# A change to a kernel

A Trainium2 kernel in Tile for eight cores. Each change is traced through the code before it is run; then its result is given, and at the end why.

## The inputs

From the reference program:

~~~python
kernel_name = 'mk_adj_preln_d2_adj_512_ff51d0'
_drawn_inputs = setup_float32
def setup_float32(seed: int = 0):
    np.random.seed(seed)
    _w = jnp.asarray
    def _rec_inputs():
        import jax
        import jax.numpy as jnp
        _gk = jax.random.key(0)
        x = -0.000125 + 0.9999 * jax.random.normal(jax.random.fold_in(_gk, 1), (16, 1024, 512), jnp.float32)
        _a = jax.random.bernoulli(jax.random.fold_in(_gk, 2), 0.03125, (1024, 1024))
        _af = _a.astype(jnp.float32)
        adj = _af
        return x, adj
    x, adj = _rec_inputs()
    def _L0_gnn_setup():
        import jax, jax.numpy as jnp
        import numpy as np
        ALPHA = 0.2
        key = jax.random.key(0)
        k0, k1, k2, k3 = jax.random.split(key, 4)
        B, N, C, F = (64, 1024, 512, 512)
        x = jax.random.normal(k0, (B, N, C), dtype=jnp.float32)
        W = jax.random.normal(k1, (C, F), dtype=jnp.float32) * (1.414 / np.sqrt(C + F))
        a = jax.random.normal(k2, (2 * F, 1), dtype=jnp.float32) * (1.414 / np.sqrt(2 * F + 1))
        beta = jnp.ones((1,), dtype=jnp.float32)
        mask = (jax.random.uniform(k3, (N, N)) < 0.3).astype(jnp.float32)
        return {'x': x, 'W': W, 'a': a, 'beta': beta, 'mask': mask}
    _L0_gnn_all = _L0_gnn_setup()
    _L0_gnn_in = {k: v for k, v in _L0_gnn_all.items() if k in ('W', 'a', 'beta', )}
    del _L0_gnn_all
    def _L1_gnn_setup():
        import jax, jax.numpy as jnp
        import numpy as np
        B, N, D, O = (8, 4096, 512, 512)
        key = jax.random.key(0)
        k1, k2, k3, k4 = jax.random.split(key, 4)
        x = jax.random.normal(k1, (B, N, D), dtype=jnp.float32)
        adj = jax.random.uniform(k2, (N, N), dtype=jnp.float32)
        weight = jax.random.normal(k3, (D, O), dtype=jnp.float32) * 0.02
        bias = jax.random.normal(k4, (O,), dtype=jnp.float32) * 0.02
        return {'x': x, 'adj': adj, 'weight': weight, 'bias': bias}
    _L1_gnn_all = _L1_gnn_setup()
    _L1_gnn_in = {k: v for k, v in _L1_gnn_all.items() if k in ('weight', 'bias', )}
    del _L1_gnn_all
    return {
        "x": x,
        "adj": adj,
        "L0_gnn_W": _L0_gnn_in["W"],
        "L0_gnn_a": _L0_gnn_in["a"],
        "L0_gnn_beta": _L0_gnn_in["beta"],
        "L1_gnn_weight": _L1_gnn_in["weight"],
        "L1_gnn_bias": _L1_gnn_in["bias"],
    }
def setup_float32(seed=0):
    import zlib
    import numpy as np
    out = dict(_drawn_inputs(seed))
    spreads = {}
    factors = {'L0_gnn_a': 8.0, 'L1_gnn_bias': 8.0}
    for name, (base, spread) in spreads.items():
        noise = np.random.default_rng([zlib.crc32(name.encode()), seed]).standard_normal(out[name].shape)
        drawn = base * np.exp(spread * noise) if base else spread * noise
        out[name] = jnp.asarray(drawn.astype(out[name].dtype))
    for name, factor in factors.items():
        out[name] = (out[name] * factor).astype(out[name].dtype)
    return out
def setup_inputs():
    return {k: jnp.asarray(v).astype(jnp.bfloat16) for k, v in setup_float32(0).items()}
~~~

## The kernel

This version passes the check below.

~~~python
import concourse.bass as bass
import concourse.tile as tile
from concourse import mybir
from concourse.libnrt import (
    PhysicalAddress,
    get_dma_mask_from_physical,
    logical_to_physical_core_id,
)
from concourse.masks import make_identity
ACT = mybir.ActivationFunctionType
ALU = mybir.AluOpType
F32 = mybir.dt.float32
BF16 = mybir.dt.bfloat16
ENG = mybir.EngineType
P = 128
NT = 8
C = 512
KC = 4
EPS = 1e-5
SLOPE = 0.2
PR = {
    "ap": ["DVE", "DVE", "DVE", "POOL", "DVE", "POOL", "DVE", "POOL"],
    "va": ([0, 1] * 4, [0, 1] * 4),
    "prep": -209,
    "tail": 196,
    "xb": (517, 501),
    "ln": -432,
    "lnd": 157,
    "s1": 211,
    "h1": 374,
    "h1d": 178,
    "adj": -1301,
    "sm1": -1045,
    "sm1d": -122,
    "att1": -420,
    "l1": (0, -106, 312, 401),
    "ev": ["DVE", "ACT", "ACT", "DVE", "DVE", "DVE", "DVE", "DVE"],
    "h0": -343,
    "lm": ([0, 1, 0, 0, 0, 0, 0, 1], [0, 1, 0, 0, 1, 1, 1, 1]),
    "ue": ([1, 0, 0, 0, 0, 0, 0, 0], [0, 0, 0, 1, 0, 0, 0, 0]),
    "he": (["ACT", "DVE", "DVE", "ACT", "ACT", "DVE", "ACT", "DVE"], ["DVE", "DVE", "ACT", "ACT", "ACT", "DVE", "ACT", "ACT"]),
}
class Token:
    def __init__(self, res):
        self.res, self.left = res, 0
class Op:
    def __init__(self, eng, dur, prio, fn, deps, acq, use, lag=0.0):
        self.lag = lag
        self.eng, self.dur, self.prio, self.fn = eng, dur, prio, fn
        self.deps = [d for d in deps if d is not None]
        self.acq, self.use = acq, use
        self.end = None
class Plan:
    LAT = 0.13
    def __init__(self, slots):
        self.free = dict(slots)
        self.ops = []
    def token(self, res):
        return Token(res)
    def add(self, eng, dur, prio, fn, deps=(), acq=(), use=(), lag=0.0):
        op = Op(eng, dur, prio, fn, deps, list(acq), list(use), lag)
        for tk in op.use:
            tk.left += 1
        self.ops.append(op)
        return op
    def order(self):
        import heapq
        users = {}
        missing = {}
        for op in self.ops:
            missing[op] = len(op.deps)
            for d in op.deps:
                users.setdefault(d, []).append(op)
        ready_at = {op: 0.0 for op in self.ops}
        engines = {op.eng: 0.0 for op in self.ops}
        waiting = {e: [] for e in engines}
        for op in self.ops:
            if missing[op] == 0:
                waiting[op.eng].append(op)
        now, events, out, seq = 0.0, [], [], 0
        pending = []
        while len(out) < len(self.ops):
            for ev in [p for p in pending if p[0] <= now + 1e-9]:
                pending.remove(ev)
                self.free[ev[1]] += 1
            for e in engines:
                if engines[e] > now + 1e-9:
                    continue
                best = None
                for op in waiting[e]:
                    if ready_at[op] > now + 1e-9 or any(self.free[t.res] <= 0 for t in op.acq):
                        continue
                    if best is None or op.prio < best.prio:
                        best = op
                if best is None:
                    continue
                waiting[e].remove(best)
                for t in best.acq:
                    self.free[t.res] -= 1
                best.start, best.end = now, now + best.dur
                engines[e] = best.end
                heapq.heappush(events, best.end)
                out.append(best)
                for t in best.use:
                    t.left -= 1
                    t.last = max(getattr(t, "last", 0.0), best.end + best.lag)
                    if t.left == 0:
                        pending.append((t.last + self.LAT, t.res))
                        heapq.heappush(events, t.last + self.LAT)
                for u in users.get(best, ()):
                    missing[u] -= 1
                    lat = best.lag + (0.07 if u.eng == e else self.LAT)
                    ready_at[u] = max(ready_at[u], best.end + lat)
                    heapq.heappush(events, best.end + lat)
                    if missing[u] == 0:
                        waiting[u.eng].append(u)
            if len(out) == len(self.ops):
                break
            nxt = None
            while events:
                t = heapq.heappop(events)
                if t > now + 1e-9:
                    nxt = t
                    break
            assert nxt is not None, "no group can start"
            now = nxt
        self.span = max(op.end for op in self.ops)
        return out
def input_shard_spec():
    return {"x": (("core_a", "core_b", "hbm"), None, None)}
def kernel(tc: tile.TileContext, ins: dict, outs: list) -> None:
    nc = tc.nc
    x, adj, w0 = ins["x"], ins["adj"], ins["L0_gnn_W"]
    avec, beta = ins["L0_gnn_a"], ins["L0_gnn_beta"]
    w1, bias = ins["L1_gnn_weight"], ins["L1_gnn_bias"]
    out = outs[0]
    groups = [list(range(8))]
    from contextlib import ExitStack
    with ExitStack() as es:
        pool = lambda name, bufs=1, **kw: es.enter_context(tc.sbuf_pool(name=name, bufs=bufs, **kw))
        const = pool("const")
        persist = pool("persist")
        arena = pool("arena")
        arena2 = pool("arena2")
        small = pool("small", 6)
        dram = es.enter_context(tc.tile_pool(name="dram", bufs=1, space=bass.MemoryType.DRAM))
        s2d = dram.tile([2 * NT, P], F32, name="s2d")
        work = pool("work", 2)
        ps = es.enter_context(tc.psum_pool(name="ps", bufs=7))
        ps_s = es.enter_context(tc.psum_pool(name="ps_s", bufs=1))
        xg = [[persist.tile([P, 2, C], BF16, name=f"x{b}_{g}") for g in range(4)] for b in range(2)]
        xt = [[xg[b][t // 2][:, t % 2, :] for t in range(NT)] for b in range(2)]
        a_sb = const.tile([P, 2, 4], BF16, name="a_sb")
        beta_b = const.tile([P, 1], BF16, name="beta_b")
        w1s = const.tile([P, KC, C], BF16, name="w1s")
        bias_b = arena.tile([P, C], BF16, name="bias_b", offset=43008)
        biasm1 = const.tile([P, C], F32, name="biasm1")
        adjT = persist.tile([P, NT, 1024], BF16, name="adjT")
        hn2 = [[persist.tile([P, C], BF16, name=f"hn2{b}_{t}") for t in range(NT)] for b in range(2)]
        hnT = [[arena.tile([P, KC, 512], BF16, name=f"hnT{b}_{g}", offset=(2 * b + g) * 4096) for g in range(2)] for b in range(2)]
        wT = arena.tile([P, KC, 4, P], BF16, name="wT", offset=16384)
        w0s = arena.tile([P, KC, C], BF16, name="w0s", offset=36864)
        adjg = [arena2.tile([P, 2, 1024], BF16, name=f"adj{g}", offset=4096 * g) for g in range(4)]
        adjs = [adjg[t // 2][:, t % 2, :] for t in range(NT)]
        h = [
            [arena.tile([P, C], BF16, name=f"h0_{t}", offset=20480 + 1024 * t) for t in range(NT)],
            [arena2.tile([P, C], BF16, name=f"h1_{t}", offset=16384 + 1024 * t) for t in range(NT)],
        ]
        s28 = [arena.tile([P, 1024], F32, name="s28_0", offset=28672), arena2.tile([P, 1024], F32, name="s28_1", offset=24576)]
        s22 = [arena.tile([P, 1024], F32, name="s22_0", offset=32768), arena2.tile([P, 1024], F32, name="s22_1", offset=28672)]
        s1 = [const.tile([P, 2, NT], F32, name=f"s1_{b}") for b in range(2)]
        ident = const.tile([P, P], BF16, name="ident")
        mv1 = [const.tile([P, NT, 2], F32, name=f"mv1_{b}") for b in range(2)]
        identb = const.tile([P, P], BF16, name="identb")
        identf = arena.tile([P, P], F32, name="identf", offset=40960)
        mhalf = const.tile([P, 8], F32, name="mhalf")
        beta_f = const.tile([P, 1], F32, name="beta_f")
        v_sb = const.tile([P, KC, 2], BF16, name="v_sb")
        v2b = arena.tile([P, KC, P], BF16, name="v2b", offset=44032)
        N_L, N_P, N_PT = 3, 3, 4
        ring = {"L": (32768, 4096, N_L), "Pm": (32768 + 4096 * N_L, 2048, N_P), "PT": (32768 + 4096 * N_L + 2048 * N_P, 2048, N_PT)}
        turns = {k: 0 for k in ring}
        def rotating(kind, shape, dt):
            base, size, n = ring[kind]
            k = turns[kind]
            turns[kind] += 1
            return arena2.tile(shape, dt, name=f"{kind}{k}", offset=base + size * (k % n))
        pl = Plan({"bk": 7, "sps": 1, "hn": 3, "L": N_L, "Pm": N_P, "PT": N_PT, "t": 2, "r": 2, "u": 2, "x1p": 5, "yT": 2, "ost": 3})
        add, token = pl.add, pl.token
        def load(at, dst, srcap, prio):
            return add("IN%d" % prio, at, 0, lambda: nc.sync.dma_start(out=dst, in_=srcap))
        loads = []
        clock = [2.0]
        def queue(dst, srcap, us):
            clock[0] += us
            loads.append((dst, srcap))
            return add("IN%d" % len(loads), clock[0], 0, None)
        ld_x = [[None] * NT, [None] * NT]
        def load_x(b, g, n):
            for k in range(n):
                srcap = x[b, (2 * g + k * 2 // n) * P : (2 * g + (k + 1) * 2 // n) * P, :].rearrange("(t p) c -> p t c", p=P)
                o = queue(xg[b][g][:, k * 2 // n : (k + 1) * 2 // n, :], srcap, 0.78 / n)
                for t in range(k * 2 // n, (k + 1) * 2 // n):
                    ld_x[b][2 * g + t] = o
        load_x(0, 0, 2)
        load_x(0, 1, 1)
        ld_w0 = queue(w0s[:], w0[:, :].rearrange("(k p) f -> p k f", p=P), 1.5)
        ld_a = queue(a_sb[:], avec[:, :].rearrange("(s p k) o -> p s (k o)", s=2, k=4), 0.05)
        load_x(0, 2, 1)
        load_x(0, 3, 1)
        ld_beta = queue(beta_b[:], beta[:].partition_broadcast(P), 0.05)
        ld_adj = []
        for g in range(4):
            o = queue(adjg[g][:], adj[2 * g * P : (2 * g + 2) * P, :].rearrange("(t p) m -> p t m", p=P), 1.55)
            ld_adj += [o, o]
        for g in range(4):
            load_x(1, g, 1)
        ld_bias = queue(bias_b[:], bias[:].partition_broadcast(P), 0.4)
        ld_w1 = queue(w1s[:], w1[:, :].rearrange("(k p) f -> p k f", p=P), 1.5)
        add("SP", clock[0] - 4.0, -2000, None)
        V = {}
        def mk_const():
            make_identity(nc, ident[:])
            nc.gpsimd.tensor_copy(identf[:], ident[:])
            nc.gpsimd.memset(mhalf[:], -0.5)
        o_const = add("POOL", 1.0, -1000, mk_const)
        o_beta = add("POOL", 0.2, -900, lambda: nc.gpsimd.tensor_copy(beta_f[:], beta_b[:]), [ld_beta])
        o_beta = add("POOL", 0.35, -900, lambda: nc.gpsimd.tensor_scalar(identb[:], ident[:], beta_f[:], 0.0, op0=ALU.mult, op1=ALU.add), [o_beta, o_const])
        o_bias = add("POOL", 1.45, 60, lambda: nc.gpsimd.tensor_scalar(biasm1[:], bias_b[:], -1.0, None, op0=ALU.add), [ld_bias])
        def prep_v():
            w0k = w0s.rearrange("p c (q k) -> p c k q", k=4)
            evs = []
            for ct in range(KC):
                tk = token("bk")
                def tr(ct=ct):
                    V["wtp", ct] = ps.tile([P, NT, P], BF16, tag="bank", name="bank")
                    for k in range(4):
                        nc.tensor.transpose(V["wtp", ct][:, k, :], w0k[:, ct, k, :], ident[:])
                o = add("PE", 0.4, -480 + ct, tr, [ld_w0, o_const], [tk], [tk])
                evs.append(add("ACT", 0.5, -480 + ct, lambda ct=ct: nc.scalar.copy(wT[:, ct], V["wtp", ct][:, 0:4, :]), [o], [], [tk]))
            tk = token("sps")
            def mmv():
                V["vps"] = ps_s.tile([P, KC, 2], F32, name="sps")
                for ct in range(KC):
                    for k in range(4):
                        nc.tensor.matmul(V["vps"][:, ct, :], lhsT=wT[:, ct, k, :], rhs=a_sb[:, :, k], start=(k == 0), stop=(k == 3))
            o = add("PE", 1.0, -470, mmv, evs + [ld_a], [tk], [tk])
            o1 = add("DVE", 0.1, -470, lambda: nc.vector.tensor_copy(v_sb[:], V["vps"][:]), [o], [], [tk])
            o2 = add("DVE", 0.4, -469, lambda: nc.vector.tensor_copy(v2b[:], v_sb[:, :, 1:2].to_broadcast([P, KC, P])), [o1])
            return o1, o2
        def stats(keys, srcs, prio, depss):
            n, key0, os_ = len(keys), keys[0], []
            for q, key in enumerate(keys):
                def f(q=q, key=key):
                    if q == 0:
                        if key0[0] == "ln1":
                            V[key0, "mvs"] = mv1[key0[1]][:, key0[2] : key0[2] + n, :]
                        else:
                            V[key0, "mvs"] = small.tile([P, n, 2], F32, name="mvs")
                    V[key, "mv"] = V[key0, "mvs"][:, q, :]
                    st = V[key, "st"] = small.tile([P, 6], F32, name="st")
                    nc.vector.bn_stats(st[:], srcs[q]())
                o = add("DVE", 0.61, prio, f, list(depss[q]) + os_[:1])
                def f2(key=key):
                    nc.vector.bn_aggr(V[key, "mv"], V[key, "st"][:])
                os_.append(add("DVE", 0.09, prio, f2, [o]))
            def f3():
                ve = V[key0, "ve"] = small.tile([P, n], F32, name="ve")
                nc.vector.tensor_scalar(ve[:], V[key0, "mvs"][:, :, 1], EPS, None, op0=ALU.add)
            o = add("DVE", 0.07, prio, f3, os_)
            def f4():
                rs = V[key0, "rss"] = small.tile([P, n], F32, name="rss")
                nc.gpsimd.tensor_tensor(rs[:], V[key0, "ve"][:], mhalf[:, 0:n], op=ALU.pow)
            o = add("POOL", 0.51, prio, f4, [o, o_const])
            def f5():
                nm = V[key0, "nms"] = small.tile([P, n], F32, name="nms")
                nc.vector.scalar_tensor_tensor(nm[:], V[key0, "mvs"][:, :, 0], -1.0, V[key0, "rss"][:], op0=ALU.mult, op1=ALU.mult)
                for q, key in enumerate(keys):
                    V[key, "rs"], V[key, "nmr"] = V[key0, "rss"][:, q : q + 1], nm[:, q : q + 1]
            return add("DVE", 0.07, prio, f5, [o])
        o_hnT = [[None] * NT, [None] * NT]
        def lh(b, t, k):
            return hnT[b][t // 4][:, k, (t % 4) * P : (t % 4 + 1) * P]
        def ln1(b, ts, prio, engs):
            keys = [("ln1", b, t) for t in ts]
            o = stats(keys, [lambda t=t: xt[b][t] for t in ts], prio, [[ld_x[b][t]] for t in ts])
            for k, t in enumerate(ts):
                ln1_tile(b, t, prio + k, engs[k], keys[k], o)
        def ln1_tile(b, t, prio, apply_eng, key, o):
            tkh = token("hn")
            def ap():
                hn = V[key, "hn"] = work.tile([P, C], BF16, name="hn", bufs=3)
                mv, rs, nm = V[key, "mv"], V[key, "rs"], V[key, "nmr"]
                if apply_eng == "ACT":
                    nc.scalar.activation(hn[:], xt[b][t], ACT.Identity, bias=nm, scale=rs)
                elif apply_eng == "POOL":
                    nc.gpsimd.tensor_scalar(hn[:], xt[b][t], rs, nm, op0=ALU.mult, op1=ALU.add)
                else:
                    nc.vector.tensor_scalar(hn[:], xt[b][t], rs, nm, op0=ALU.mult, op1=ALU.add)
            if b == 1:
                def ap():
                    hn = V[key, "hn"] = work.tile([P, C], BF16, name="hn", bufs=3)
                    nc.scalar.activation(hn[:], xt[b][t], ACT.Relu, bias=V[key, "nmr"], scale=V[key, "rs"])
                o = add("ACT", 0.72, prio, ap, [o], [tkh], [tkh])
                dst = hnT[b][t // 4][:, :, (t % 4) * P : (t % 4 + 1) * P]
                o_hnT[b][t] = add("SP", 1.16, prio, lambda: nc.sync.dma_start_transpose(out=dst, in_=V[key, "hn"][:]), [o], [], [tkh], lag=2.0)
                return
            o = add(apply_eng, {"ACT": 0.72, "POOL": 0.65, "DVE": 0.33}[apply_eng], prio, ap, [o], [tkh], [tkh])
            tk = token("bk")
            def tr():
                tp = V[key, "tp"] = ps.tile([P, NT, P], BF16, tag="bank", name="bank")
                for k in range(KC):
                    nc.tensor.transpose(tp[:, k, :], V[key, "hn"][:, k * P : (k + 1) * P], ident[:])
            o = add("PE", 0.3, prio, tr, [o, o_const], [tk], [tk, tkh])
            dst = hnT[b][t // 4][:, :, (t % 4) * P : (t % 4 + 1) * P]
            o_hnT[b][t] = add("ACT", 0.49, prio, lambda: nc.scalar.activation(dst, V[key, "tp"][:, 0:4, :], ACT.Relu), [o], [], [tk])
        def smm(b, prio, ov1, ov2):
            oo = []
            for g in range(2):
                tk = token("bk")
                def f(g=g):
                    sp = V["s2", b, g] = ps.tile([P, 512], F32, tag="bank", name="bank")
                    for k in range(KC):
                        nc.tensor.matmul(sp[:], lhsT=v2b[:, k, :], rhs=hnT[b][g][:, k, :], start=(k == 0), stop=(k == KC - 1))
                o = add("PE", 1.06, prio + g, f, o_hnT[b][4 * g : 4 * g + 4] + [ov2], [tk], [tk])
                oo.append(add("ACT", 0.5, prio + g, lambda g=g: nc.scalar.mul(s22[b][:, g * 512 : (g + 1) * 512], V["s2", b, g][:], SLOPE), [o], [], [tk]))
                oo.append(add("DVE", 0.6, prio + g, lambda g=g: nc.vector.tensor_scalar(s28[b][:, g * 512 : (g + 1) * 512], V["s2", b, g][:], 1.0 - SLOPE, None, op0=ALU.mult), [o], [], [tk]))
            oo += scol(b, prio + 2, ov1, 1)[1]
            return oo
        def scol(b, prio, ov1, n):
            tk, o = token("sps"), []
            for t in range(NT):
                def f(t=t):
                    if t == 0:
                        V["s1", b] = ps_s.tile([P, NT, 2], F32, name="sps")
                    for k in range(KC):
                        nc.tensor.matmul(V["s1", b][:, t, 0:n], lhsT=lh(b, t, k), rhs=v_sb[:, k, 0:n], start=(k == 0), stop=(k == KC - 1))
                o.append(add("PE", 0.25, prio, f, [o_hnT[b][t], ov1] + o[:1], [tk] if t == 0 else [], [tk]))
            o1 = add("DVE", 0.08, prio, lambda: nc.vector.tensor_copy(s1[b][:, 0], V["s1", b][:, :, 0]), o, [], [tk])
            o2 = add("DVE", 0.08, prio, lambda: nc.vector.tensor_scalar(s1[b][:, 1], V["s1", b][:, :, 0], SLOPE, None, op0=ALU.mult), o, [], [tk])
            if n == 1:
                return o, [o1, o2]
            def f():
                V["s2c"] = arena.tile([P, 2, NT], F32, name="s2c", offset=41984)
                nc.vector.tensor_scalar(V["s2c"][:, 0], V["s1", b][:, :, 1], 1.0 - SLOPE, None, op0=ALU.mult)
            o3 = add("DVE", 0.08, prio, f, o, [], [tk])
            o4 = add("DVE", 0.08, prio, lambda: nc.vector.tensor_scalar(V["s2c"][:, 1], V["s1", b][:, :, 1], SLOPE, None, op0=ALU.mult), [o3], [], [tk])
            return [o3, o4], [o1, o2]
        def smm_dram(b, prio, ov1):
            o, oo = scol(b, prio, ov1, 2)
            tk = token("bk")
            def f():
                V["s2t"] = ps.tile([2 * NT, P], F32, tag="bank", name="bank")
                nc.tensor.transpose(V["s2t"][:], V["s2c"].rearrange("p a t -> p (a t)"), identf[:])
            o = add("PE", 0.3, prio, f, o + [o_const], [tk], [tk])
            def f():
                V["s2r"] = arena.tile([2 * NT, P], F32, name="s2r", offset=41472)
                nc.scalar.copy(V["s2r"][:], V["s2t"][:])
            o = add("ACT", 0.2, prio, f, [o], [], [tk])
            o = add("SP", 0.38, prio, lambda: nc.sync.dma_start(out=s2d[:], in_=V["s2r"][:]), [o], lag=1.8)
            row = s2d[:, :].rearrange("(a t) p -> a (t p)", a=2)
            o_a = add("SP", 0.38, prio, lambda: nc.sync.dma_start(out=s28[b][:], in_=row[0].partition_broadcast(P)), [o], lag=3.0)
            o_b = add("SP", 0.38, prio, lambda: nc.sync.dma_start(out=s22[b][:], in_=row[1].partition_broadcast(P)), [o], lag=4.2)
            return oo + [o_a, o_b]
        o_h = [[None] * NT, [None] * NT]
        def hmm(b, t, prio, eng):
            tk = token("bk")
            def f():
                hp = V["hp", b, t] = ps.tile([P, C], F32, tag="bank", name="bank")
                for k in range(KC):
                    nc.tensor.matmul(hp[:], lhsT=lh(b, t, k), rhs=w0s[:, k, :], start=(k == 0), stop=(k == KC - 1))
            o = add("PE", 1.06, prio, f, [o_hnT[b][t], ld_w0], [tk], [tk])
            cp = nc.scalar.copy if eng == "ACT" else nc.vector.tensor_copy
            o_h[b][t] = add(eng, 0.5 if eng == "ACT" else 0.61, prio, lambda: cp(h[b][t][:], V["hp", b, t][:]), [o], [], [tk])
        def sm(b, i, prio, o_s, ev_eng):
            tkL, tkP, tkT, tkt = token("L"), token("Pm"), token("PT"), token("bk")
            if PR["lm"][b][i] == 1:
                def f():
                    L = V["L", b, i] = rotating("L", [P, 1024], F32)
                    nc.vector.tensor_scalar(L[:], s28[b][:], s1[b][:, 0, i : i + 1], s1[b][:, 1, i : i + 1], op0=ALU.add, op1=ALU.max)
                o = add("DVE", 0.72, prio + PR["prep"], f, o_s, [tkL], [tkL])
                o = add("POOL", 2.3, prio, lambda: nc.gpsimd.tensor_tensor(V["L", b, i][:], V["L", b, i][:], s22[b][:], op=ALU.add), [o])
            else:
                def f():
                    L = V["L", b, i] = rotating("L", [P, 1024], F32)
                    if PR["lm"][b][i] == 2:
                        nc.scalar.activation(L[:], s28[b][:], ACT.Identity, bias=s1[b][:, 0, i : i + 1])
                    else:
                        nc.gpsimd.tensor_scalar(L[:], s28[b][:], 1.0, s1[b][:, 0, i : i + 1], op0=ALU.mult, op1=ALU.add)
                if PR["lm"][b][i] == 2:
                    o = add("ACT", 1.05, prio + PR["prep"], f, o_s, [tkL], [tkL])
                else:
                    o = add("POOL", 1.12, prio + PR["prep"], f, o_s, [tkL], [tkL])
                def f():
                    L = V["L", b, i]
                    nc.vector.scalar_tensor_tensor(L[:], L[:], s1[b][:, 1, i : i + 1], s22[b][:], op0=ALU.max, op1=ALU.add)
                o = add("DVE", 1.2, prio, f, [o])
            def f():
                L = V["L", b, i]
                m = V["m", b, i] = small.tile([P, 1], F32, name="m")
                nc.vector.tensor_tensor_reduce(L[:], L[:], adjs[i], 1.0, -3.0e38, ALU.mult, ALU.max, m[:])
            o = add("DVE", 1.15, prio, f, [o, ld_adj[i]])
            def f():
                nm = V["nm", b, i] = small.tile([P, 1], F32, name="nm")
                nc.vector.tensor_scalar(nm[:], V["m", b, i][:], -1.0, None, op0=ALU.mult)
            o = add("DVE", 0.07, prio - 5, f, [o])
            def f():
                Pm = V["Pm", b, i] = rotating("Pm", [P, 1024], BF16)
                Z = V["Z", b, i] = small.tile([P, 1], F32, name="Z")
                nc.scalar.activation(Pm[:], V["L", b, i][:], ACT.Exp, bias=V["nm", b, i][:], accum_out=Z[:])
            o_e = add("ACT", 1.14, prio, f, [o], [tkP], [tkL, tkP])
            def f():
                blk = V["Pm", b, i][:, i * P : (i + 1) * P]
                nc.vector.scalar_tensor_tensor(blk, identb[:], V["Z", b, i][:], blk, op0=ALU.mult, op1=ALU.add)
            o_d = add("DVE", 0.27, prio - 5, f, [o_e, o_beta])
            def f():
                rz = V["rz", b, i] = small.tile([P, 1], F32, name="rz", bufs=10)
                nc.vector.reciprocal(rz[:], V["Z", b, i][:])
            o_rz = add("DVE", 0.08, prio - 4, f, [o_e])
            if ev_eng == "SP":
                def f():
                    PT = V["PT", b, i] = rotating("PT", [P, NT, P], BF16)
                    nc.sync.dma_start_transpose(out=PT[:], in_=V["Pm", b, i][:])
                return add("SP", 1.18, prio - 5, f, [o_d], [tkT], [tkP, tkT], lag=2.0), o_rz, tkT
            def f():
                tp = V["tp", b, i] = ps.tile([P, NT, P], BF16, tag="bank", name="bank")
                for j in range(NT):
                    nc.tensor.transpose(tp[:, j, :], V["Pm", b, i][:, j * P : (j + 1) * P], ident[:])
            o = add("PE", 0.55, prio - 5, f, [o_d, o_const], [tkt, tkT], [tkt, tkP])
            def f():
                PT = V["PT", b, i] = rotating("PT", [P, NT, P], BF16)
                (nc.scalar.copy if ev_eng == "ACT" else nc.vector.tensor_copy)(PT[:], V["tp", b, i][:])
            o = add(ev_eng, 0.91 if ev_eng == "ACT" else 0.61, prio - 5, f, [o], [], [tkt, tkT])
            return o, o_rz, tkT
        o_hn2 = [[None] * NT, [None] * NT]
        o_x1b = [[None] * NT, [None] * NT]
        o_att = [[None] * NT, [None] * NT]
        def att(b, i, prio, smr, pe_prio=None):
            o_pt, o_rz, tkT = smr
            tkm, tkt, tkr, tku, tkx = token("bk"), token("t"), token("r"), token("u"), token("x1p")
            def f():
                zp = V["zp", b, i] = ps.tile([P, C], F32, tag="bank", name="bank")
                for j in range(NT):
                    nc.tensor.matmul(zp[:], lhsT=V["PT", b, i][:, j, :], rhs=h[b][j][:], start=(j == 0), stop=(j == NT - 1))
            o_att[b][i] = o = add("PE", 2.12, pe_prio if pe_prio is not None else prio, f, [o_pt] + o_h[b], [tkm], [tkm, tkT])
            def f():
                t_ = V["t", b, i] = work.tile([P, C], F32, name="t_")
                nc.scalar.activation(t_[:], V["zp", b, i][:], ACT.Exp, scale=V["rz", b, i][:])
            o1 = add("ACT", 0.58, prio, f, [o, o_rz], [tkt], [tkm, tkt])
            def f():
                r_ = V["r", b, i] = work.tile([P, C], F32, name="r_")
                nc.scalar.activation(r_[:], V["zp", b, i][:], ACT.Relu, scale=V["rz", b, i][:])
            o2 = add("ACT", 0.58, prio, f, [o, o_rz], [tkr], [tkm, tkr])
            va = PR["va"][b][i] and not PR["ue"][b][i]
            if PR["ue"][b][i]:
                def f():
                    u_ = V["u", b, i] = work.tile([P, C], F32, name="u_")
                    nc.gpsimd.tensor_scalar(u_[:], V["t", b, i][:], 1.0, 0.0, op0=ALU.min, op1=ALU.max)
                o = add("POOL", 0.65, prio + PR["tail"], f, [o1], [tku], [tkt, tku])
                o = add("POOL", 1.13, prio + PR["tail"], lambda: nc.gpsimd.tensor_tensor(V["u", b, i][:], V["u", b, i][:], V["r", b, i][:], op=ALU.add), [o, o2], [], [tkr, tku])
            else:
                def f():
                    u_ = V["u", b, i] = work.tile([P, C], F32, name="u_")
                    su = None
                    if va:
                        su = V["su", b, i] = small.tile([P, 1], F32, name="su")[:]
                    nc.vector.scalar_tensor_tensor(u_[:], V["t", b, i][:], 1.0, V["r", b, i][:], op0=ALU.min, op1=ALU.add, accum_out=su)
                o = add("DVE", 0.67 if va else 0.61, prio + PR["tail"], f, [o1, o2], [tku], [tkt, tkr, tku])
            o_u = o
            def f():
                x1p = V["x1p", b, i] = work.tile([P, C], F32, name="x1p", bufs=5)
                nc.gpsimd.tensor_tensor(x1p[:], V["u", b, i][:], xt[b][i], op=ALU.add)
            o_x = add("POOL", 1.13, prio + PR["tail"], f, [o], [tkx], [tku, tkx])
            key = ("ln2", b, i)
            if va:
                pr = prio + PR["tail"]
                def f():
                    nm = V[key, "nmean"] = small.tile([P, 1], F32, name="nmean")
                    nc.vector.tensor_scalar(nm[:], V["su", b, i], -1.0 / C, mv1[b][:, i, 0:1], op0=ALU.mult, op1=ALU.subtract)
                o = add("DVE", 0.07, pr, f, [o_u])
                def f():
                    q = V[key, "ssq"] = small.tile([P, 1], F32, name="ssq")
                    nc.scalar.activation(hn2[b][i][:], V["x1p", b, i][:], ACT.Square, bias=V[key, "nmean"][:], accum_out=q[:])
                o = add("ACT", 0.72, pr, f, [o, o_x])
                def f():
                    ve = V[key, "ve"] = small.tile([P, 1], F32, name="ve")
                    nc.vector.tensor_scalar(ve[:], V[key, "ssq"][:], 1.0 / C, EPS, op0=ALU.mult, op1=ALU.add)
                o = add("DVE", 0.07, pr, f, [o])
                def f():
                    rs = V[key, "rst"] = small.tile([P, 1], F32, name="rss")
                    V[key, "rs"] = rs[:]
                    nc.gpsimd.tensor_tensor(rs[:], V[key, "ve"][:], mhalf[:, 0:1], op=ALU.pow)
                o = add("POOL", 0.51, pr, f, [o])
                def f():
                    nm = small.tile([P, 1], F32, name="nms")
                    V[key, "nmr"] = nm[:]
                    nc.vector.tensor_tensor(nm[:], V[key, "nmean"][:], V[key, "rs"], op=ALU.mult)
                o = add("DVE", 0.07, pr, f, [o])
            else:
                o = stats([key], [lambda: V["x1p", b, i][:]], prio + PR["tail"], [[o_x]])
            o_hn2[b][i] = add("ACT", 0.72, prio + PR["tail"], lambda: nc.scalar.activation(hn2[b][i][:], V["x1p", b, i][:], ACT.Relu, bias=V[key, "nmr"], scale=V[key, "rs"]), [o], [], [tkx])
            o_x1b[b][i] = add("POOL", 1.24, PR["xb"][b] + i, lambda: nc.gpsimd.tensor_tensor(xt[b][i], V["x1p", b, i][:], biasm1[:], op=ALU.add), [o_x, o_bias], [], [tkx])
        recv = [
            [arena.tile([P, 7, 2, C], BF16, name=f"recv0_{q}", offset=q * 14336) for q in range(4)],
            [arena2.tile([P, 7, 2, C], BF16, name=f"recv1_{q}", offset=q * 14336) for q in range(4)],
        ]
        ov = out[:, :, :].rearrange("(r b) (q t p) c -> b q p r t c", b=2, t=2, p=P)
        live = {}
        def open_coll(k):
            if k == 1:
                live.pop(0).close()
            live[k] = ExitStack()
            bufs = recv[0][0:3] if k == 0 else [recv[0][3]] + recv[1]
            V["c", k] = live[k].enter_context(tc.collective(replica_groups=groups, shared_outs=[r[:] for r in bufs], sems=3 if k == 0 else 10, alternate_barrier_sems=True))
        def flat(ap):
            return ap[:, 0, :] if ap.shape[1] == 1 else ap.rearrange("p t c -> p (t c)")
        def send(b, q, t0, nt, ch=None):
            cs = slice(0, C) if ch is None else slice(ch * 256, ch * 256 + 256)
            st, rv = V["ost", b, q, t0][:, 0:nt, cs], recv[b][q][:, :, t0 : t0 + nt, cs]
            if b == 0 and q < 3:
                c = V["c", 0]
                sem = c.sems[q]
            else:
                c = V["c", 1]
                sem = c.sems[8 if b == 0 else 2 * q + t0 + 2 * (ch or 0)]
            for arm in tc.SwitchCoreId([ENG.Pool, ENG.SP], n=256):
                base = arm.logical - arm.logical % 8
                rank = arm.logical % 8
                phys = lambda r: logical_to_physical_core_id(base + r, arm.node_id_4)
                if rank == 0:
                    c.wait_entry_barrier(synchronizes=[])
                    nc.sync.dma_start(out=ov[b, q, :, 0, t0 : t0 + nt, cs], in_=st)
                    total = sum(bin(get_dma_mask_from_physical(phys(r), phys(0))).count("1") for r in range(1, 8))
                    c.wait_inc(sem, total, acquire=[rv])
                    for t in range(nt):
                        nc.sync.dma_start(out=ov[b, q, :, 1:4, t0 + t, cs], in_=rv[:, 0:3, t])
                        nc.sync.dma_start(out=ov[b, q, :, 4:8, t0 + t, cs], in_=rv[:, 3:7, t])
                else:
                    dst = PhysicalAddress.from_phys(phys(0))
                    c.remote_dma(
                        flat(rv[:, rank - 1]),
                        flat(st),
                        remote_sem=sem,
                        pid=dst.pnc,
                        routing_id=dst.rid,
                        dma_engine_mask=get_dma_mask_from_physical(phys(rank), phys(0)),
                    )
        o_adjT = []
        def adj_t(j, prio):
            f = lambda: nc.sync.dma_start_transpose(out=adjT[:, :, j * P : (j + 1) * P], in_=adjs[j])
            o_adjT.append(add("SP", 1.18, prio, f, [ld_adj[j]], lag=2.0))
        o_open = [None, None]
        o_send = []
        def layer1(b, q, t0, nt, prio, halves=False):
            tky, tko = token("yT"), token("ost")
            n0, nn = q * 256 + t0 * P, nt * P
            ev = []
            for dh in range(2):
                tk = token("bk")
                def f(dh=dh):
                    yp = V["yp", b, q, t0, dh] = ps.tile([P, 2, 256], F32, tag="bank", name="bank")
                    for d2 in range(2):
                        d = 2 * dh + d2
                        for m in range(NT):
                            nc.tensor.matmul(yp[:, d2, 0:nn], lhsT=hn2[b][m][:, d * P : (d + 1) * P], rhs=adjT[:, m, n0 : n0 + nn], start=(m == 0), stop=(m == NT - 1))
                o = add("PE", 1.06 * nt, prio, f, o_hn2[b] + o_adjT, [tk] + ([tky] if dh == 0 else []), [tk])
                def f(dh=dh):
                    if dh == 0:
                        V["yT", b, q, t0] = work.tile([P, KC, 256], BF16, name="yT")
                    nc.scalar.copy(V["yT", b, q, t0][:, 2 * dh : 2 * dh + 2, 0:nn], V["yp", b, q, t0, dh][:, :, 0:nn])
                o = add("ACT", 0.07 + 0.21 * nt, prio - 500, f, [o] + ev, [], [tk, tky])
                ev.append(o)
            if halves:
                tks = token("ost")
                for ch in range(2):
                    tk = token("bk")
                    cs = slice(ch * 256, ch * 256 + 256)
                    def f(ch=ch, cs=cs):
                        op = V["op", b, q, t0, ch] = ps.tile([P, C], F32, tag="bank", name="bank")
                        for d in range(KC):
                            nc.tensor.matmul(op[:, 0:256], lhsT=V["yT", b, q, t0][:, d, 0:P], rhs=w1s[:, d, cs], start=(d == 0), stop=(d == KC - 1))
                    o = add("PE", 0.53, prio + 0.5 + 0.1 * ch, f, ev + [ld_w1], [tk], [tk, tky])
                    def f(ch=ch, cs=cs):
                        if ch == 0:
                            V["ost", b, q, t0] = work.tile([P, 2, C], BF16, name="ost", bufs=3)
                        nc.vector.tensor_tensor(V["ost", b, q, t0][:, 0, cs], V["op", b, q, t0, ch][:, 0:256], xt[b][2 * q + t0][:, cs], op=ALU.add)
                    o = add("DVE", 0.36, prio - 500, f, [o, o_x1b[b][2 * q + t0]], [tks] if ch == 0 else [], [tk, tks])
                    o = add("POOL", 0.3, prio - 2000, lambda ch=ch: send(b, q, t0, 1, ch), [o, o_open[1]], [], [tks], lag=2.9)
                    o_send.append(o)
                    add("OUT", 1.5, prio, None, [o])
                return
            fin = []
            for t in range(nt):
                tk = token("bk")
                def f(t=t):
                    op = V["op", b, q, t0 + t] = ps.tile([P, C], F32, tag="bank", name="bank")
                    for d in range(KC):
                        nc.tensor.matmul(op[:], lhsT=V["yT", b, q, t0][:, d, t * P : (t + 1) * P], rhs=w1s[:, d, :], start=(d == 0), stop=(d == KC - 1))
                o = add("PE", 1.06, prio + 0.5, f, ev + [ld_w1], [tk], [tk, tky])
                def f(t=t):
                    if t == 0:
                        V["ost", b, q, t0] = work.tile([P, 2, C], BF16, name="ost", bufs=3)
                    nc.vector.tensor_tensor(V["ost", b, q, t0][:, t, :], V["op", b, q, t0 + t][:], xt[b][2 * q + t0 + t], op=ALU.add)
                fin.append(add("DVE", 0.66, prio - 500, f, [o, o_x1b[b][2 * q + t0 + t]] + fin, [tko] if t == 0 else [], [tk, tko]))
            o = add("POOL", 0.3, prio - 2000, lambda: send(b, q, t0, nt), fin + [o_open[0 if b == 0 and q < 3 else 1]], [], [tko], lag=1.7 + 2.4 * nt)
            o_send.append(o)
            add("OUT", 2.9 * nt, prio, None, [o])
        ln1(0, [0], -500, PR["ap"][0:1])
        ln1(0, [1], -499, PR["ap"][1:2])
        ov1, ov2 = prep_v()
        for g in range(1, 4):
            ln1(0, [2 * g, 2 * g + 1], -500 + 2 * g, PR["ap"][2 * g : 2 * g + 2])
        os0 = smm(0, -400, ov1, ov2)
        for t in range(NT):
            hmm(0, t, PR["h0"] + t, PR["he"][0][t])
        for i in range(NT):
            att(0, i, 10 * i, sm(0, i, 10 * i, os0, "SP"))
        for g in range(2):
            ln1(1, range(4 * g, 4 * g + 4), PR["ln"] + PR["lnd"] * g, [""] * 4)
        os1 = smm_dram(1, PR["s1"], ov1)
        for t in range(NT):
            hmm(1, t, PR["h1"] + PR["h1d"] * t, PR["he"][1][t])
        for t in range(NT):
            adj_t(t, PR["adj"] + t)
        o_open[0] = add("POOL", 0.3, -1000, lambda: open_coll(0), o_att[0] + o_h[0] + o_h[1] + os0 + os1 + o_adjT, lag=3.0)
        sm1 = [sm(1, i, PR["sm1"] + PR["sm1d"] * i, os1, PR["ev"][i]) for i in range(NT)]
        for i in range(NT):
            att(1, i, 150 + i, sm1[i], pe_prio=PR["att1"] + 10 * i)
        for q in range(3):
            layer1(0, q, 0, 2, 300 + PR["l1"][q])
        o_open[1] = add("POOL", 0.3, -1000, lambda: open_coll(1), o_att[1] + o_h[1] + o_send, lag=3.0)
        layer1(0, 3, 0, 2, 300 + PR["l1"][3])
        for q in range(4):
            for t in range(2):
                layer1(1, q, t, 1, 500 + 2 * q + t, q == 3 and t == 1)
        order = pl.order()
        for dst, srcap in loads:
            nc.sync.dma_start(out=dst, in_=srcap)
        with tc.manual_schedule(engines={ENG.PE, ENG.DVE, ENG.Activation, ENG.Pool, ENG.SP}):
            for op in order:
                if op.fn is not None:
                    op.fn()
            live.pop(1).close()
~~~

## The check

Each version is built for the chip and then run in the instruction-level simulator with its race detector on. The run must end, and the outputs must be finite and agree with the reference within bounds. A version can fail by a data race, a semaphore race, a deadlock, NaN or inf, wrong values, a read of memory that it has not written, or a refusal by the build. The simulator fills memory that was never written with NaN and refuses most reads of bytes that still belong to an earlier tile. Tile gives a tile its slot at its first write; tiles of one tag take their slots in the order in which the code first writes them, while other ready work may be reordered; a deadlock over slots is found when the kernel is built.

## Change 1, to the kernel above

~~~diff
--- before.py
+++ after.py
@@ -19,26 +19,28 @@
 EPS = 1e-5
 SLOPE = 0.2
 PR = {
-    "ap": ["DVE", "DVE", "DVE", "POOL", "DVE", "POOL", "DVE", "POOL"],
-    "va": ([0, 1] * 4, [0, 1] * 4),
-    "prep": -209,
-    "tail": 196,
-    "xb": (517, 501),
-    "ln": -432,
-    "lnd": 157,
-    "s1": 211,
-    "h1": 374,
-    "h1d": 178,
-    "adj": -1301,
-    "sm1": -1045,
-    "sm1d": -122,
-    "att1": -420,
-    "l1": (0, -106, 312, 401),
-    "ev": ["DVE", "ACT", "ACT", "DVE", "DVE", "DVE", "DVE", "DVE"],
-    "h0": -343,
-    "lm": ([0, 1, 0, 0, 0, 0, 0, 1], [0, 1, 0, 0, 1, 1, 1, 1]),
-    "ue": ([1, 0, 0, 0, 0, 0, 0, 0], [0, 0, 0, 1, 0, 0, 0, 0]),
-    "he": (["ACT", "DVE", "DVE", "ACT", "ACT", "DVE", "ACT", "DVE"], ["DVE", "DVE", "ACT", "ACT", "ACT", "DVE", "ACT", "ACT"]),
+    "early": (0, 1),
+    "part": 150,
+    "ap": ["ACT", "POOL", "DVE", "POOL", "POOL", "POOL", "ACT", "POOL"],
+    "va": ([0, 0, 0, 1, 0, 0, 0, 0], [0, 1, 0, 1, 1, 1, 0, 0]),
+    "prep": -678,
+    "tail": 143,
+    "xb": (1220, 465),
+    "ln": -234,
+    "lnd": 309,
+    "s1": 363,
+    "h1": -855,
+    "h1d": 1483,
+    "adj": -1364,
+    "sm1": -225,
+    "sm1d": -1016,
+    "att1": -414,
+    "l1": (106, 447, 357, 482),
+    "ev": ["DVE", "DVE", "DVE", "ACT", "DVE", "ACT", "ACT", "DVE"],
+    "h0": 141,
+    "lm": ([2, 0, 1, 0, 0, 1, 2, 2], [0, 1, 1, 2, 1, 2, 0, 1]),
+    "ue": ([1, 0, 1, 0, 0, 0, 0, 0], [0, 0, 1, 0, 0, 0, 1, 0]),
+    "he": (["DVE", "ACT", "ACT", "ACT", "ACT", "ACT", "ACT", "ACT"], ["ACT", "DVE", "ACT", "DVE", "DVE", "ACT", "DVE", "ACT"]),
 }
 class Token:
     def __init__(self, res):
@@ -54,6 +56,7 @@
     LAT = 0.13
     def __init__(self, slots):
         self.free = dict(slots)
+        self.names = {k: list(range(n)) for k, n in slots.items()}
         self.ops = []
     def token(self, res):
         return Token(res)
@@ -82,7 +85,8 @@
         while len(out) < len(self.ops):
             for ev in [p for p in pending if p[0] <= now + 1e-9]:
                 pending.remove(ev)
-                self.free[ev[1]] += 1
+                self.free[ev[1].res] += 1
+                self.names[ev[1].res].append(ev[1].slot)
             for e in engines:
                 if engines[e] > now + 1e-9:
                     continue
@@ -97,6 +101,7 @@
                 waiting[e].remove(best)
                 for t in best.acq:
                     self.free[t.res] -= 1
+                    t.slot = self.names[t.res].pop(0)
                 best.start, best.end = now, now + best.dur
                 engines[e] = best.end
                 heapq.heappush(events, best.end)
@@ -105,7 +110,7 @@
                     t.left -= 1
                     t.last = max(getattr(t, "last", 0.0), best.end + best.lag)
                     if t.left == 0:
-                        pending.append((t.last + self.LAT, t.res))
+                        pending.append((t.last + self.LAT, t))
                         heapq.heappush(events, t.last + self.LAT)
                 for u in users.get(best, ()):
                     missing[u] -= 1
@@ -179,12 +184,9 @@
         v2b = arena.tile([P, KC, P], BF16, name="v2b", offset=44032)
         N_L, N_P, N_PT = 3, 3, 4
         ring = {"L": (32768, 4096, N_L), "Pm": (32768 + 4096 * N_L, 2048, N_P), "PT": (32768 + 4096 * N_L + 2048 * N_P, 2048, N_PT)}
-        turns = {k: 0 for k in ring}
-        def rotating(kind, shape, dt):
+        def rotating(kind, token, shape, dt):
             base, size, n = ring[kind]
-            k = turns[kind]
-            turns[kind] += 1
-            return arena2.tile(shape, dt, name=f"{kind}{k}", offset=base + size * (k % n))
+            return arena2.tile(shape, dt, name=f"{kind}{token.slot}", offset=base + size * token.slot)
         pl = Plan({"bk": 7, "sps": 1, "hn": 3, "L": N_L, "Pm": N_P, "PT": N_PT, "t": 2, "r": 2, "u": 2, "x1p": 5, "yT": 2, "ost": 3})
         add, token = pl.add, pl.token
         def load(at, dst, srcap, prio):
@@ -203,11 +205,10 @@
                 for t in range(k * 2 // n, (k + 1) * 2 // n):
                     ld_x[b][2 * g + t] = o
         load_x(0, 0, 2)
-        load_x(0, 1, 1)
+        for g in range(1, 4):
+            load_x(0, g, 1)
         ld_w0 = queue(w0s[:], w0[:, :].rearrange("(k p) f -> p k f", p=P), 1.5)
         ld_a = queue(a_sb[:], avec[:, :].rearrange("(s p k) o -> p s (k o)", s=2, k=4), 0.05)
-        load_x(0, 2, 1)
-        load_x(0, 3, 1)
         ld_beta = queue(beta_b[:], beta[:].partition_broadcast(P), 0.05)
         ld_adj = []
         for g in range(4):
@@ -376,13 +377,13 @@
             tkL, tkP, tkT, tkt = token("L"), token("Pm"), token("PT"), token("bk")
             if PR["lm"][b][i] == 1:
                 def f():
-                    L = V["L", b, i] = rotating("L", [P, 1024], F32)
+                    L = V["L", b, i] = rotating("L", tkL, [P, 1024], F32)
                     nc.vector.tensor_scalar(L[:], s28[b][:], s1[b][:, 0, i : i + 1], s1[b][:, 1, i : i + 1], op0=ALU.add, op1=ALU.max)
                 o = add("DVE", 0.72, prio + PR["prep"], f, o_s, [tkL], [tkL])
                 o = add("POOL", 2.3, prio, lambda: nc.gpsimd.tensor_tensor(V["L", b, i][:], V["L", b, i][:], s22[b][:], op=ALU.add), [o])
             else:
                 def f():
-                    L = V["L", b, i] = rotating("L", [P, 1024], F32)
+                    L = V["L", b, i] = rotating("L", tkL, [P, 1024], F32)
                     if PR["lm"][b][i] == 2:
                         nc.scalar.activation(L[:], s28[b][:], ACT.Identity, bias=s1[b][:, 0, i : i + 1])
                     else:
@@ -405,7 +406,7 @@
                 nc.vector.tensor_scalar(nm[:], V["m", b, i][:], -1.0, None, op0=ALU.mult)
             o = add("DVE", 0.07, prio - 5, f, [o])
             def f():
-                Pm = V["Pm", b, i] = rotating("Pm", [P, 1024], BF16)
+                Pm = V["Pm", b, i] = rotating("Pm", tkP, [P, 1024], BF16)
                 Z = V["Z", b, i] = small.tile([P, 1], F32, name="Z")
                 nc.scalar.activation(Pm[:], V["L", b, i][:], ACT.Exp, bias=V["nm", b, i][:], accum_out=Z[:])
             o_e = add("ACT", 1.14, prio, f, [o], [tkP], [tkL, tkP])
@@ -419,7 +420,7 @@
             o_rz = add("DVE", 0.08, prio - 4, f, [o_e])
             if ev_eng == "SP":
                 def f():
-                    PT = V["PT", b, i] = rotating("PT", [P, NT, P], BF16)
+                    PT = V["PT", b, i] = rotating("PT", tkT, [P, NT, P], BF16)
                     nc.sync.dma_start_transpose(out=PT[:], in_=V["Pm", b, i][:])
                 return add("SP", 1.18, prio - 5, f, [o_d], [tkT], [tkP, tkT], lag=2.0), o_rz, tkT
             def f():
@@ -428,7 +429,7 @@
                     nc.tensor.transpose(tp[:, j, :], V["Pm", b, i][:, j * P : (j + 1) * P], ident[:])
             o = add("PE", 0.55, prio - 5, f, [o_d, o_const], [tkt, tkT], [tkt, tkP])
             def f():
-                PT = V["PT", b, i] = rotating("PT", [P, NT, P], BF16)
+                PT = V["PT", b, i] = rotating("PT", tkT, [P, NT, P], BF16)
                 (nc.scalar.copy if ev_eng == "ACT" else nc.vector.tensor_copy)(PT[:], V["tp", b, i][:])
             o = add(ev_eng, 0.91 if ev_eng == "ACT" else 0.61, prio - 5, f, [o], [], [tkt, tkT])
             return o, o_rz, tkT
@@ -551,6 +552,13 @@
             o_adjT.append(add("SP", 1.18, prio, f, [ld_adj[j]], lag=2.0))
         o_open = [None, None]
         o_send = []
+        def f_acc(b, q, t0, dh, m, n0, nn):
+            if m == 0:
+                V["yp", b, q, t0, dh] = ps.tile([P, 2, 256], F32, tag="bank", name="bank")
+            yp = V["yp", b, q, t0, dh]
+            for d2 in range(2):
+                d = 2 * dh + d2
+                nc.tensor.matmul(yp[:, d2, 0:nn], lhsT=hn2[b][m][:, d * P : (d + 1) * P], rhs=adjT[:, m, n0 : n0 + nn], start=(m == 0 and d2 == 0), stop=(m == NT - 1 and d2 == 1), skip_group_check=True)
         def layer1(b, q, t0, nt, prio, halves=False):
             tky, tko = token("yT"), token("ost")
             n0, nn = q * 256 + t0 * P, nt * P
@@ -558,17 +566,22 @@
             for dh in range(2):
                 tk = token("bk")
                 def f(dh=dh):
-                    yp = V["yp", b, q, t0, dh] = ps.tile([P, 2, 256], F32, tag="bank", name="bank")
-                    for d2 in range(2):
-                        d = 2 * dh + d2
-                        for m in range(NT):
-                            nc.tensor.matmul(yp[:, d2, 0:nn], lhsT=hn2[b][m][:, d * P : (d + 1) * P], rhs=adjT[:, m, n0 : n0 + nn], start=(m == 0), stop=(m == NT - 1))
-                o = add("PE", 1.06 * nt, prio, f, o_hn2[b] + o_adjT, [tk] + ([tky] if dh == 0 else []), [tk])
+                    for m in range(NT):
+                        f_acc(b, q, t0, dh, m, n0, nn)
+                if b == 0 and q in PR["early"]:
+                    o = None
+                    for m in range(NT):
+                        first = m == 0
+                        o = add("PE", 0.133 * nt, (prio if m == NT - 1 else PR["part"] + 40 * q + 10 * dh + m), lambda m=m, dh=dh: f_acc(b, q, t0, dh, m, n0, nn), [o_hn2[b][m], o] + o_adjT, [tk] if first else [], [tk])
+                    o_pe = o
+                else:
+                    o_pe = add("PE", 1.06 * nt, prio, f, o_hn2[b] + o_adjT, [tk] + ([tky] if dh == 0 else []), [tk])
+                o = o_pe
                 def f(dh=dh):
                     if dh == 0:
                         V["yT", b, q, t0] = work.tile([P, KC, 256], BF16, name="yT")
                     nc.scalar.copy(V["yT", b, q, t0][:, 2 * dh : 2 * dh + 2, 0:nn], V["yp", b, q, t0, dh][:, :, 0:nn])
-                o = add("ACT", 0.07 + 0.21 * nt, prio - 500, f, [o] + ev, [], [tk, tky])
+                o = add("ACT", 0.07 + 0.21 * nt, prio - 500, f, [o] + ev, [tky] if dh == 0 and b == 0 and q in PR["early"] else [], [tk, tky])
                 ev.append(o)
             if halves:
                 tks = token("ost")
~~~

### Trace

1. The diff, hunk by hunk.
 - `PR`: adds `"early": (0, 1)` and `"part": 150`, changes priorities and engine picks, and uses `lm` value 2.
 - `Plan.__init__`: adds `self.names`, a list of slot numbers per resource.
 - `order()`, three places: `names.pop(0)` on acquire, `append` of `slot` on release; `pending` now carries the token.
 - `rotating`: the offset comes from `token.slot`, and the names become `L0..L2`, `Pm0..Pm2`, `PT0..PT3`, in `arena2`.
 - Loads: all of batch 0's x go before `w0s` and `a_sb`.
 - `sm`: five calls pass `tkL`, `tkP` or `tkT`.
 - `f_acc` is new: a PSUM tile `[P, 2, 256]` F32, one bank.
 - `layer1`: q 0 and 1 of batch 0 split into eight PE ops per `dh`; the `yT` token moves to the ACT copy.

2. Plan slots. Is a slot handed out twice? `L` starts as `[0,1,2]`. The first three acquires pop 0, 1, 2. A fourth needs `self.free[t.res] > 0`, which rises only together with `names[...].append(ev[1].slot)`. `free` and the list length move in step, so `pop(0)` always finds an entry. `pending.remove(ev)` compares a float and a token by identity, and the heap still holds floats only. A token enters `pending` when `t.left == 0`, once, since every use is counted in `add` before ordering. In `halves` `tko` is never used or acquired, so it has no slot to return. Closed.

3. Rotating tiles. Does the byte range of a new `L` overlap a live one? Slot s covers 32768+4096s; Pm starts at 45056, PT at 51200 and ends at 59392. Two live tokens hold different slots. The `PT` tile is made in the evacuation, while `tkT` is acquired by the PE transpose before it; `slot` is therefore set. For `ev_eng == "SP"` the DMA itself acquires it. `tkL`, `tkP` and `tkT` are locals of each `sm` call, so closures do not mix.

4. Repeated names. `L0` is now a tag with several tiles in a `bufs=1` pool. Is the earlier one released before the next first write? `tkL` is used last by the Exp, `tkP` by `o_d`'s successor transpose, and `tkT` by the attention matmul. A new acquire comes only after those end plus `LAT`, and `order()` appends ops in start order, so every access of the old tile is emitted earlier. Does anything outside the token read them? `o_d` touches Pm after the Exp, and the transpose depends on `o_d`. Nothing touches L after the Exp. Closed; dropping the turn counter also removes dependence on FIFO release.

5. PSUM accumulation. For `dh=0, m=0`: `d2=0` has `start=True`, `d2=1` has `start=False`. The Trainium skill's PSUM page says a first matmul clears the bits of the whole 2 KiB bank on its quadrants, and that a matmul without the flag overwrites where the bit is clear. `yp` is 2·256·4 = 2048 bytes, exactly one bank. So `d2=0` clears both halves and writes columns 0..255; `d2=1` finds clear bits at 256..511 and overwrites. At m=4 both add. At m=7 both add, and `stop` is set on `d2=1`. With `nn=128` the columns are 0..127 and 256..383, still disjoint. A second start would have wiped `d2=0`; `start=(m == 0 and d2 == 0)` prevents that. `skip_group_check=True` covers the group that does not carry its own stop.

6. Interleaving. Between m=0 and m=1 other PE work may use `start=True`. Can that clear `yp`'s bits? Clearing is per bank, and each live `ps` tile has its own bank: 7 in `ps`, 1 in `ps_s`. The chain `[o_hn2[b][m], o] + o_adjT` keeps m in order, and each op has `[tk]` in `use`, so the bank is held until the ACT copy. Who writes `hn2[0][m]` first? For `va` tiles ACT's Square uses it as scratch, and the final Relu is `o_hn2`, which the step waits for. The `adjT` writes are all in `o_adjT`, filled before `layer1` is called.

7. Bank deadlock. Early groups can hold 4 of 7 banks (q 0 and 1, two `dh` each) while waiting for batch 0's last `hn2`. Do the producers of `hn2` need more than 3? `att` takes one bank and releases it after the two ACT reads, and no op holds a bank while waiting to acquire another. `hmm` likewise takes one. `yT` is acquired at the ACT copy only after all eight m steps, so two waiting groups do not block others by `yT`. For `dh=1` the ACT copy depends on `ev`, so the tile exists. In emission order an acquire always follows the final use of some earlier token, hence a slot is free if Tile takes slots from a free pool.

8. Small tiles have no tokens; `bufs=6`. Can the new priorities exceed six? `nmean`, `su` and `ssq` belong to `va and not ue`: batch 0 i=3, batch 1 i=1,3,4,5, five in all. `m` and `nm` are bounded by three L slots, roughly. `rz` has 10: Pm 3 plus PT 4 gives seven, plus finished matmuls waiting for ACT. `nms` is held by LN2 tiles (at most five, by `x1p`) and two LN1 groups of batch 1; seven is conceivable only if both LN1 groups wait while all five LN2 tiles wait on ACT. LN1 has the better priority (-234 and 75 onward, against 143 onward), so that coincidence is unlikely, though the printed lines do not exclude it.

9. Priorities. `h1d` 1483 gives hmm(1,7) priority 9526. Could `att` for batch 1 starve? Its deps include `o_h[1]`; PE picks any ready op when idle, and the hmm ops need only `hnT`, `w0s` and a bank. Sends wait on `o_open[0]`, which also needs them, so the remaining work runs dry and they run. Delay, not a cycle.

10. Collective buffers. recv 0..2 cover arena bytes 0..43007. `open_coll(0)` depends on `o_att[0] + o_h[0] + o_h[1] + os0 + os1 + o_adjT`; the readers of `hnT`, `w0s`, `s28_0`, `identf`, `s2c` all precede those. recv1 covers `arena2` 0..57343; `open_coll(1)` depends on `o_att[1]` and `o_send`. The batch 0 early groups touch none of these bytes.

11. New engine picks. `lm == 2` runs `nc.scalar.activation(L[:], s28[b][:], ACT.Identity, bias=...)`, SBUF to SBUF, with a `[P,1]` bias; its deps `o_s` include the writers of `s28` and `s1`. `ap == "ACT"` is the same form with a scale. POOL applies read SBUF only. The load move keeps `ld_w0` on transposes and `hmm`; bytes and names are unchanged.

12. Weighing. The riskiest new access is the accumulation into `yp[:, 1]` without a start flag, closed by `start=(m == 0 and d2 == 0)` in a tile of exactly one bank. What remains is a slot shortage in `small` or in the banks under the new order, possible but not shown. The forecast is a pass.

Verdict before the run: it passes the check (chance of passing: 78 in 100).

### Result

The version passed the check.

## Why change 1 passed

A near version deadlocked:

~~~text
concourse.bass_interp.DeadlockException: Deadlock detected!
Tile L14_1298 (needed by I-1299, InstTensorScalarPtr from kernel.py::381) is waiting for a slot of tag 'offset=40960 bytes=4096 bufs=1 align_bytes=32' of pool 'arena2' (bufs=1); all of that tag's slots are held by L11_1198.
If the tiles on a line above must be live at the same time, raise bufs= for their tag or give some of them another tag.
If tiles on the same bytes must be live at the same time, give one of them other bytes, for example with offset= or a larger ring window.
[cut]
~~~

From that version to this one (the hunks that bear on the fault; 3 others are left out):

~~~diff
--- before.py
+++ after.py
@@ -57,4 +57,5 @@
     def __init__(self, slots):
         self.free = dict(slots)
+        self.names = {k: list(range(n)) for k, n in slots.items()}
         self.ops = []
     def token(self, res):
@@ -85,5 +86,6 @@
             for ev in [p for p in pending if p[0] <= now + 1e-9]:
                 pending.remove(ev)
-                self.free[ev[1]] += 1
+                self.free[ev[1].res] += 1
+                self.names[ev[1].res].append(ev[1].slot)
             for e in engines:
                 if engines[e] > now + 1e-9:
@@ -100,4 +102,5 @@
                 for t in best.acq:
                     self.free[t.res] -= 1
+                    t.slot = self.names[t.res].pop(0)
                 best.start, best.end = now, now + best.dur
                 engines[e] = best.end
@@ -108,5 +111,5 @@
                     t.last = max(getattr(t, "last", 0.0), best.end + best.lag)
                     if t.left == 0:
-                        pending.append((t.last + self.LAT, t.res))
+                        pending.append((t.last + self.LAT, t))
                         heapq.heappush(events, t.last + self.LAT)
                 for u in users.get(best, ()):
@@ -182,10 +185,7 @@
         N_L, N_P, N_PT = 3, 3, 4
         ring = {"L": (32768, 4096, N_L), "Pm": (32768 + 4096 * N_L, 2048, N_P), "PT": (32768 + 4096 * N_L + 2048 * N_P, 2048, N_PT)}
-        turns = {k: 0 for k in ring}
-        def rotating(kind, shape, dt):
+        def rotating(kind, token, shape, dt):
             base, size, n = ring[kind]
-            k = turns[kind]
-            turns[kind] += 1
-            return arena2.tile(shape, dt, name=f"{kind}{k}", offset=base + size * (k % n))
+            return arena2.tile(shape, dt, name=f"{kind}{token.slot}", offset=base + size * token.slot)
         pl = Plan({"bk": 7, "sps": 1, "hn": 3, "L": N_L, "Pm": N_P, "PT": N_PT, "t": 2, "r": 2, "u": 2, "x1p": 5, "yT": 2, "ost": 3})
         add, token = pl.add, pl.token
@@ -378,5 +378,5 @@
             if PR["lm"][b][i] == 1:
                 def f():
-                    L = V["L", b, i] = rotating("L", [P, 1024], F32)
+                    L = V["L", b, i] = rotating("L", tkL, [P, 1024], F32)
                     nc.vector.tensor_scalar(L[:], s28[b][:], s1[b][:, 0, i : i + 1], s1[b][:, 1, i : i + 1], op0=ALU.add, op1=ALU.max)
                 o = add("DVE", 0.72, prio + PR["prep"], f, o_s, [tkL], [tkL])
@@ -384,5 +384,5 @@
             else:
                 def f():
-                    L = V["L", b, i] = rotating("L", [P, 1024], F32)
+                    L = V["L", b, i] = rotating("L", tkL, [P, 1024], F32)
                     if PR["lm"][b][i] == 2:
                         nc.scalar.activation(L[:], s28[b][:], ACT.Identity, bias=s1[b][:, 0, i : i + 1])
@@ -559,5 +559,5 @@
             for d2 in range(2):
                 d = 2 * dh + d2
-                nc.tensor.matmul(yp[:, d2, 0:nn], lhsT=hn2[b][m][:, d * P : (d + 1) * P], rhs=adjT[:, m, n0 : n0 + nn], start=(m == 0), stop=(m == NT - 1), skip_group_check=True)
+                nc.tensor.matmul(yp[:, d2, 0:nn], lhsT=hn2[b][m][:, d * P : (d + 1) * P], rhs=adjT[:, m, n0 : n0 + nn], start=(m == 0 and d2 == 0), stop=(m == NT - 1 and d2 == 1), skip_group_check=True)
         def layer1(b, q, t0, nt, prio, halves=False):
             tky, tko = token("yT"), token("ost")
~~~

The riskiest lines choose the bytes of each rotating tile. `Plan` counts three free `L` slots, and releases need not come in request order. In the near version `rotating` used `offset=base + size * (k % n)`, which assumes they do. The message fits: 14 % 3 and 11 % 3 are both 2, and 32768 + 4096·2 = 40960. The plan had a free `L`, but L14 was pinned to the bytes L11 still held. I-1299 matches the DVE `tensor_scalar` that first writes L14; likely a remaining access of L11 stood behind it in the fixed engine order (the message does not name that one).

Now `t.slot = self.names[t.res].pop(0)` takes a slot whose release the plan has seen, and `append(ev[1].slot)` returns it beside the `free` count. Every access of the old tile is then emitted before the new first write, so this wait points backwards. The rule comes from the code and the message.

The kernel before the change also had `k % n`; only the order that its `PR` values produced protected it, and no line enforced that.

The near version held a second fault, not run: `start=(m == 0)` for both `d2`. By the Trainium skill's PSUM page the second start clears the whole bank's bits, so m = 1 would overwrite the first half's m = 0 term. `start=(m == 0 and d2 == 0)` prevents it.

On a chip. No chip run of this version is shown, and a pass in the simulator leaves that open.

The trace in hindsight. The forecast was right. Steps 2 to 4 decided it, step 4 with "dropping the turn counter also removes dependence on FIFO release"; step 5 correctly closed the accumulation, and the passing version does not have that fault.

Step 4 is false in "`L0` is now a tag": the message shows the tag formed from offset and bytes, `offset=40960 bytes=4096`, shared there by L11 and L14. Step 8 is false in "conceivable only if": batch 0's `ln1` has five `stats` groups, which with batch 1's two also makes seven `nms` tiles. That step rested on a guess about coincidence; the result settles its doubt, and step 7's about banks, for this build only.

To carry over. When a plan counts free slots but the code picks the bytes by a turn counter modulo the ring size, check that releases come in request order under the new priorities, or that the released slot itself is handed on. When an accumulation loop is turned inside out over two halves of one PSUM bank, check that only the bank's first matmul carries the start flag.
